# A change to a kernel

A Trainium2 kernel in Tile for eight cores. Each change is traced through the code before it is run; then its result is given, and at the end why.

## The inputs

From the reference program:

~~~python
kernel_name = 'mk_adj_resnorm_d2_adj_512_899bd4'
~~~

The reference program's inputs, by name, type and shape, before any split over the cores:

~~~text
x: bfloat16 [32, 512, 512]
adj: bfloat16 [512, 512]
L0_gnn_weight: bfloat16 [512, 512]
L0_gnn_bias: bfloat16 [512]
L1_gnn_w_qkv: bfloat16 [512, 1536]
L1_gnn_w_proj: bfloat16 [512, 512]
L1_gnn_b_proj: bfloat16 [512]
L1_gnn_ln_gamma: bfloat16 [512]
L1_gnn_ln_beta: bfloat16 [512]
~~~

## The kernel

This version passes the check below.

~~~python
import concourse.bass as bass
from concourse import mybir
from concourse.masks import make_identity
BF = mybir.dt.bfloat16
F32 = mybir.dt.float32
AF = mybir.ActivationFunctionType
OP = mybir.AluOpType
P = 128
D = 512
NT = 4
NB = 4
H = 8
HD = 64
EPS = 1e-5
def input_shard_spec():
    return {"x": (("core_a", "core_b", "hbm"), None, None)}
def kernel(tc, ins, outs):
    nc = tc.nc
    x, adj = ins["x"], ins["adj"]
    out = outs[0]
    PS = bass.MemoryType.PSUM
    from contextlib import ExitStack
    with ExitStack() as es:
        const = es.enter_context(tc.tile_pool(name="const", bufs=1))
        work = es.enter_context(tc.tile_pool(name="work", bufs=2))
        prob = es.enter_context(tc.tile_pool(name="prob", bufs=3))
        small = es.enter_context(tc.tile_pool(name="small", bufs=4))
        recvp = es.enter_context(tc.tile_pool(name="recv", bufs=1))
        work1 = es.enter_context(tc.tile_pool(name="work1", bufs=1))
        ps_s = es.enter_context(tc.tile_pool(name="ps_s", bufs=2, space=PS))
        ps_o = es.enter_context(tc.tile_pool(name="ps_o", bufs=1, space=PS))
        ps_g = es.enter_context(tc.tile_pool(name="ps_g", bufs=2, space=PS))
        ident = const.tile([P, P], BF, name="ident")
        make_identity(nc, ident[:])
        adj_sb = const.tile([P, NT, D], BF, name="adj_sb")
        nc.sync.dma_start(out=adj_sb[:], in_=adj[:, :].rearrange("(t p) m -> p t m", p=P))
        xs = []
        for b in range(NB):
            xt = const.tile([P, NT, D], BF, name=f"x{b}")
            (nc.scalar if b == 0 else nc.sync).dma_start(
                out=xt[:], in_=x[b, :, :].rearrange("(t p) d -> p t d", p=P))
            xs.append(xt)
            if b == 0:
                w0 = const.tile([P, NT, D], BF, name="w0")
                nc.scalar.dma_start(out=w0[:], in_=ins["L0_gnn_weight"][:, :].rearrange("(t p) o -> p t o", p=P))
                wq = const.tile([P, NT, 3 * D], BF, name="wq")
                nc.scalar.dma_start(out=wq[:], in_=ins["L1_gnn_w_qkv"][:, :].rearrange("(t p) o -> p t o", p=P))
                b0 = const.tile([P, D], BF, name="b0")
                nc.sync.dma_start(out=b0[:], in_=ins["L0_gnn_bias"][:].partition_broadcast(P))
        wp = const.tile([P, NT, D], BF, name="wp")
        nc.sync.dma_start(out=wp[:], in_=ins["L1_gnn_w_proj"][:, :].rearrange("(t p) o -> p t o", p=P))
        bp = const.tile([1, D], BF, name="bp")
        nc.sync.dma_start(out=bp[:], in_=ins["L1_gnn_b_proj"][:].unsqueeze(0))
        gam = const.tile([P, D], BF, name="gam")
        nc.sync.dma_start(out=gam[:], in_=ins["L1_gnn_ln_gamma"][:].partition_broadcast(P))
        bet = const.tile([P, D], BF, name="bet")
        nc.sync.dma_start(out=bet[:], in_=ins["L1_gnn_ln_beta"][:].partition_broadcast(P))
        ones_row = const.tile([1, P], BF, name="ones_row")
        nc.vector.memset(ones_row[:], 1.0)
        mhalf = const.tile([P, NT], F32, name="mhalf")
        nc.vector.memset(mhalf[:], -0.5)
        adjT = const.tile([P, NT, D], BF, name="adjT")
        maskT = const.tile([P, NT, D], BF, name="maskT")
        for m in range(NT):
            pt = ps_g.tile([P, NT, P], BF, name="pt", tag="g")
            for n in range(NT):
                nc.tensor.transpose(pt[:, n, :], adj_sb[:, n, m * P:(m + 1) * P], ident[:])
            nc.vector.tensor_copy(adjT[:, m, :], pt[:].rearrange("p n q -> p (n q)"))
            nc.vector.tensor_scalar(maskT[:, m, :], adjT[:, m, :], 0.0, None, OP.not_equal)
        wpc = const.tile([P, NT, D], BF, name="wpc")
        for t in range(NT):
            st = small.tile([P, 6], F32, name="wst")
            nc.vector.bn_stats(st[:], wp[:, t, :])
            mv = small.tile([P, 2], F32, name="wmv")
            nc.vector.bn_aggr(mv[:], st[:])
            nc.vector.tensor_scalar(wpc[:, t, :], wp[:, t, :], mv[:, 0:1], None, OP.subtract)
        bst = small.tile([1, 6], F32, name="bst")
        nc.vector.bn_stats(bst[:], bp[:])
        bmv = small.tile([1, 2], F32, name="bmv")
        nc.vector.bn_aggr(bmv[:], bst[:])
        bpc = const.tile([1, D], BF, name="bpc")
        nc.vector.tensor_scalar(bpc[:], bp[:], bmv[:, 0:1], None, OP.subtract)
        V = [const.tile([P, NT, H, HD + 1], BF, name=f"V{i}") for i in range(2)]
        for i in range(2):
            nc.gpsimd.memset(V[i][:, :, :, HD:HD + 1], 1.0)
        def rstd_of(var, n, name):
            r = small.tile([P, n], F32, name=name)
            nc.gpsimd.tensor_scalar(r[:], var, EPS, None, OP.add)
            nc.gpsimd.tensor_tensor(r[:], r[:], mhalf[:, :n], OP.pow)
            return r
        for b in range(NB):
            xt = xs[b]
            yT = work.tile([P, NT, D], BF, name="yT")
            for d in range(NT):
                pg = ps_g.tile([P, D], F32, name="pg", tag="g")
                for m in range(NT):
                    nc.tensor.matmul(pg[:], xt[:, m, d * P:(d + 1) * P], adjT[:, m, :],
                                     start=(m == 0), stop=(m == NT - 1))
                nc.scalar.copy(yT[:, d, :], pg[:])
            xb = work1.tile([P, NT, D], BF, name="xb")
            x1 = work.tile([P, NT, D], BF, name="x1")
            pre = work.tile([P, NT, D], BF, name="pre")
            mv1 = small.tile([P, NT, 2], F32, name="mv1")
            for n in range(NT):
                nc.gpsimd.tensor_tensor(xb[:, n, :], xt[:, n, :], b0[:], OP.add)
                pg = ps_g.tile([P, D], F32, name="pg", tag="g")
                for d in range(NT):
                    nc.tensor.matmul(pg[:], yT[:, d, n * P:(n + 1) * P], w0[:, d, :],
                                     start=(d == 0), stop=(d == NT - 1))
                nc.vector.tensor_tensor(pre[:, n, :], pg[:], xb[:, n, :], OP.add)
                st = small.tile([P, 6], F32, name="st1")
                nc.vector.bn_stats(st[:], pre[:, n, :])
                nc.vector.bn_aggr(mv1[:, n, :], st[:])
            r1 = rstd_of(mv1[:, :, 1], NT, "r1")
            x1T = work.tile([P, NT, D], BF, name="x1T")
            x1b = work.tile([P, NT, D], BF, name="x1b")
            for n in range(NT):
                nc.gpsimd.tensor_scalar(x1[:, n, :], pre[:, n, :], mv1[:, n, 0:1], r1[:, n:n + 1],
                                        OP.subtract, OP.mult)
                nc.gpsimd.tensor_tensor(x1b[:, n, :], x1[:, n, :], bet[:], OP.add)
            for d in range(NT):
                pt = ps_g.tile([P, NT, P], BF, name="pt", tag="g")
                for n in range(NT):
                    nc.tensor.transpose(pt[:, n, :], x1[:, n, d * P:(d + 1) * P], ident[:])
                nc.vector.tensor_copy(x1T[:, d, :], pt[:].rearrange("p n q -> p (n q)"))
            qT = work.tile([P, NT, D], BF, name="qT")
            kT = work.tile([P, NT, D], BF, name="kT")
            v = V[b % 2]
            for j in range(NT):
                for dst, off, eng in ((qT, 0, 0), (kT, D, 1)):
                    pg = ps_g.tile([P, D], F32, name="pg", tag="g")
                    for d in range(NT):
                        nc.tensor.matmul(pg[:], wq[:, d, off + j * P: off + (j + 1) * P], x1T[:, d, :],
                                         start=(d == 0), stop=(d == NT - 1))
                    if eng == 0:
                        nc.scalar.copy(dst[:, j, :], pg[:])
                    else:
                        nc.vector.tensor_copy(dst[:, j, :], pg[:])
            for n in range(NT):
                pg = ps_g.tile([P, D], F32, name="pg", tag="g")
                for d in range(NT):
                    nc.tensor.matmul(pg[:], x1T[:, d, n * P:(n + 1) * P], wq[:, d, 2 * D:3 * D],
                                     start=(d == 0), stop=(d == NT - 1))
                nc.scalar.copy(v[:, n, :, 0:HD], pg[:].rearrange("p (h e) -> p h e", h=H))
            O = work1.tile([P, NT, H, HD], BF, name="O")
            for j in range(NT):
                pr = prob.tile([P, NT, 2, D], BF, name="pr")
                for k in range(NT):
                    ps = ps_s.tile([P, 2, D], F32, name="ps")
                    for e in range(2):
                        nc.tensor.matmul(ps[:, e, :], kT[e * HD:(e + 1) * HD, j, k * P:(k + 1) * P],
                                         qT[e * HD:(e + 1) * HD, j, :], start=True, stop=True)
                    nc.scalar.activation(pr[:, k, :, :], ps[:], AF.Exp, scale=HD ** -0.5)
                    nc.vector.tensor_tensor(
                        pr[:, k, :, :], pr[:, k, :, :],
                        maskT[:, k, :].unsqueeze(1).to_broadcast([P, 2, D]), OP.mult)
                po = ps_o.tile([P, 2, D], F32, name="po")
                pov = po[:, :, 0:NT * (HD + 1)].rearrange("p e (q c) -> p e q c", q=NT)
                for e in range(2):
                    for q in range(NT):
                        for k in range(NT):
                            nc.tensor.matmul(pov[:, e, q, :], pr[:, k, e, q * P:(q + 1) * P],
                                             v[:, k, 2 * j + e, :], start=(k == 0), stop=(k == NT - 1))
                rd = small.tile([P, 2, NT], F32, name="rd")
                nc.vector.reciprocal(rd[:], pov[:, :, :, HD])
                nc.vector.tensor_tensor(
                    O[:, :, 2 * j:2 * j + 2, :].rearrange("p q e c -> p e q c"),
                    pov[:, :, :, 0:HD],
                    rd[:].unsqueeze(3).to_broadcast([P, 2, NT, HD]), OP.mult)
            OT = work1.tile([P, NT, D], BF, name="OT")
            for j in range(NT):
                pt = ps_g.tile([P, NT, P], BF, name="pt", tag="g")
                for q in range(NT):
                    nc.tensor.transpose(pt[:, q, :], O[:, q, 2 * j:2 * j + 2, :].rearrange("p e c -> p (e c)"), ident[:])
                nc.vector.tensor_copy(OT[:, j, :], pt[:].rearrange("p n q -> p (n q)"))
            z = work1.tile([P, NT, D], BF, name="z")
            res = work.tile([P, NT, D], BF, name="res")
            mv2 = small.tile([P, NT, 2], F32, name="mv2")
            for q in range(NT):
                pg = ps_g.tile([P, D], F32, name="pg", tag="g")
                for j in range(NT):
                    nc.tensor.matmul(pg[:], OT[:, j, q * P:(q + 1) * P], wpc[:, j, :],
                                     start=(j == 0), stop=False)
                nc.tensor.matmul(pg[:], ones_row[:], bpc[:], start=False, stop=True)
                st = small.tile([P, 6], F32, name="st2")
                nc.vector.bn_stats(st[:], pg[:])
                mva = small.tile([P, 2], F32, name="mva")
                nc.vector.bn_aggr(mva[:], st[:])
                ra = rstd_of(mva[:, 1:2], 1, "ra")
                p1 = work.tile([P, D], BF, name="p1")
                nc.vector.tensor_tensor(p1[:], pg[:], gam[:], OP.mult)
                p2 = work.tile([P, D], BF, name="p2")
                nc.vector.scalar_tensor_tensor(p2[:], p1[:], ra[:, 0:1], pg[:], OP.mult, OP.add)
                nc.gpsimd.tensor_tensor(z[:, q, :], p2[:], x1b[:, q, :], OP.add)
                st = small.tile([P, 6], F32, name="st3")
                nc.vector.bn_stats(st[:], z[:, q, :])
                nc.vector.bn_aggr(mv2[:, q, :], st[:])
            r2 = rstd_of(mv2[:, :, 1], NT, "r2")
            for q in range(NT):
                nc.gpsimd.tensor_scalar(res[:, q, :], z[:, q, :], mv2[:, q, 0:1], r2[:, q:q + 1],
                                        OP.subtract, OP.mult)
            every = recvp.tile([P, 8, NT * D], BF, name="every")
            with tc.collective(replica_groups=[list(range(8))], shared_outs=[every[:]], sems=1) as cc:
                (recv,) = cc.sems
                inc = cc.remote_dma_broadcast_einops(every[:], res[:].rearrange("p t d -> p (t d)"),
                                                     remote_sem=recv, repeat="R p f -> S p R f")
                cc.wait_inc(recv, inc, acquire=[every[:]])
            ov = out[:, :, :].rearrange("(r b) (t p) d -> b p r t d", b=NB, p=P)
            for r in range(8):
                nc.sync.dma_start(out=ov[b, :, r], in_=every[:, r, :].rearrange("p (t d) -> p t d", t=NT))
~~~

## The check

Each version is built for the chip and then run in the instruction-level simulator with its race detector on. The run must end, and the outputs must be finite and agree with the reference within bounds. A version can fail by a data race, a semaphore race, a deadlock, NaN or inf, wrong values, a read of memory that it has not written, or a refusal by the build. The simulator fills memory that was never written with NaN and refuses most reads of bytes that still belong to an earlier tile. Tile gives a tile its slot at its first write; tiles of one tag take their slots in the order in which the code first writes them, while other ready work may be reordered; a deadlock over slots is found when the kernel is built. The race detector takes semaphore waits and drains, with what follows from them, as order. Queue order serves between TensorE's matmuls and transposes, except in the row-tile case below; on another engine it does not order a compute instruction's write after an earlier compute instruction's read, whatever the distance. It also counts as data races, when nothing orders them, two engines on one PSUM bank and 32-partition quadrant, reads included; two matmuls from different row tiles of one tiling mode into one bank and quadrant; and two Pool instructions in which different Q7 cores both read or both write the same 16 partitions, the cores being counted from each operand's start partition. A wait on an engine's compute instruction covers its earlier compute instructions. Most reads of SBUF or PSUM bytes last written under another tensor's name are refused, padding included.

## Change 1, to the kernel above

~~~diff
--- before.py
+++ after.py
@@ -1,3 +1,4 @@
+from contextlib import ExitStack
 import concourse.bass as bass
 from concourse import mybir
 from concourse.masks import make_identity
@@ -5,6 +6,7 @@
 F32 = mybir.dt.float32
 AF = mybir.ActivationFunctionType
 OP = mybir.AluOpType
+ET = mybir.EngineType
 P = 128
 D = 512
 NT = 4
@@ -19,14 +21,13 @@
     x, adj = ins["x"], ins["adj"]
     out = outs[0]
     PS = bass.MemoryType.PSUM
-    from contextlib import ExitStack
     with ExitStack() as es:
         const = es.enter_context(tc.tile_pool(name="const", bufs=1))
         work = es.enter_context(tc.tile_pool(name="work", bufs=2))
+        work1 = es.enter_context(tc.tile_pool(name="work1", bufs=1))
         prob = es.enter_context(tc.tile_pool(name="prob", bufs=3))
-        small = es.enter_context(tc.tile_pool(name="small", bufs=4))
+        small = es.enter_context(tc.tile_pool(name="small", bufs=6))
         recvp = es.enter_context(tc.tile_pool(name="recv", bufs=1))
-        work1 = es.enter_context(tc.tile_pool(name="work1", bufs=1))
         ps_s = es.enter_context(tc.tile_pool(name="ps_s", bufs=2, space=PS))
         ps_o = es.enter_context(tc.tile_pool(name="ps_o", bufs=1, space=PS))
         ps_g = es.enter_context(tc.tile_pool(name="ps_g", bufs=2, space=PS))
@@ -55,10 +56,14 @@
         nc.sync.dma_start(out=gam[:], in_=ins["L1_gnn_ln_gamma"][:].partition_broadcast(P))
         bet = const.tile([P, D], BF, name="bet")
         nc.sync.dma_start(out=bet[:], in_=ins["L1_gnn_ln_beta"][:].partition_broadcast(P))
+        es.enter_context(tc.manual_schedule(engines={ET.PE, ET.Activation, ET.DVE, ET.Pool}))
         ones_row = const.tile([1, P], BF, name="ones_row")
         nc.vector.memset(ones_row[:], 1.0)
         mhalf = const.tile([P, NT], F32, name="mhalf")
         nc.vector.memset(mhalf[:], -0.5)
+        V = [const.tile([P, NT, H, HD + 1], BF, name=f"V{i}") for i in range(2)]
+        for i in range(2):
+            nc.gpsimd.memset(V[i][:, :, :, HD:HD + 1], 1.0)
         adjT = const.tile([P, NT, D], BF, name="adjT")
         maskT = const.tile([P, NT, D], BF, name="maskT")
         for m in range(NT):
@@ -66,145 +71,210 @@
             for n in range(NT):
                 nc.tensor.transpose(pt[:, n, :], adj_sb[:, n, m * P:(m + 1) * P], ident[:])
             nc.vector.tensor_copy(adjT[:, m, :], pt[:].rearrange("p n q -> p (n q)"))
-            nc.vector.tensor_scalar(maskT[:, m, :], adjT[:, m, :], 0.0, None, OP.not_equal)
         wpc = const.tile([P, NT, D], BF, name="wpc")
-        for t in range(NT):
-            st = small.tile([P, 6], F32, name="wst")
-            nc.vector.bn_stats(st[:], wp[:, t, :])
-            mv = small.tile([P, 2], F32, name="wmv")
-            nc.vector.bn_aggr(mv[:], st[:])
-            nc.vector.tensor_scalar(wpc[:, t, :], wp[:, t, :], mv[:, 0:1], None, OP.subtract)
-        bst = small.tile([1, 6], F32, name="bst")
-        nc.vector.bn_stats(bst[:], bp[:])
-        bmv = small.tile([1, 2], F32, name="bmv")
-        nc.vector.bn_aggr(bmv[:], bst[:])
         bpc = const.tile([1, D], BF, name="bpc")
-        nc.vector.tensor_scalar(bpc[:], bp[:], bmv[:, 0:1], None, OP.subtract)
-        V = [const.tile([P, NT, H, HD + 1], BF, name=f"V{i}") for i in range(2)]
-        for i in range(2):
-            nc.gpsimd.memset(V[i][:, :, :, HD:HD + 1], 1.0)
-        def rstd_of(var, n, name):
-            r = small.tile([P, n], F32, name=name)
+        def late_setup():
+            for m in range(NT):
+                nc.vector.tensor_scalar(maskT[:, m, :], adjT[:, m, :], 0.0, None, OP.not_equal)
+        def centre_proj():
+            for t in range(NT):
+                st = small.tile([P, 6], F32, name="wst")
+                nc.vector.bn_stats(st[:], wp[:, t, :])
+                mv = small.tile([P, 2], F32, name="wmv")
+                nc.vector.bn_aggr(mv[:], st[:])
+                nc.vector.tensor_scalar(wpc[:, t, :], wp[:, t, :], mv[:, 0:1], None, OP.subtract)
+            bst = small.tile([1, 6], F32, name="bst")
+            nc.vector.bn_stats(bst[:], bp[:])
+            bmv = small.tile([1, 2], F32, name="bmv")
+            nc.vector.bn_aggr(bmv[:], bst[:])
+            nc.vector.tensor_scalar(bpc[:], bp[:], bmv[:, 0:1], None, OP.subtract)
+        def rstd_of(var, name):
+            r = small.tile([P, 1], F32, name=name)
             nc.gpsimd.tensor_scalar(r[:], var, EPS, None, OP.add)
-            nc.gpsimd.tensor_tensor(r[:], r[:], mhalf[:, :n], OP.pow)
+            nc.gpsimd.tensor_tensor(r[:], r[:], mhalf[:, :1], OP.pow)
             return r
-        for b in range(NB):
+        T = {}
+        def pre_units(b):
             xt = xs[b]
             yT = work.tile([P, NT, D], BF, name="yT")
-            for d in range(NT):
+            x1 = work.tile([P, NT, D], BF, name="x1")
+            x1T = work.tile([P, NT, D], BF, name="x1T")
+            x1b = work.tile([P, NT, D], BF, name="x1b")
+            qT = work.tile([P, NT, D], BF, name="qT")
+            kT = work.tile([P, NT, D], BF, name="kT")
+            v = V[b % 2]
+            T[b] = dict(x1b=x1b, qT=qT, kT=kT, v=v)
+            xb = work1.tile([P, NT, D], BF, name="xb")
+            def u_y(d):
                 pg = ps_g.tile([P, D], F32, name="pg", tag="g")
                 for m in range(NT):
                     nc.tensor.matmul(pg[:], xt[:, m, d * P:(d + 1) * P], adjT[:, m, :],
                                      start=(m == 0), stop=(m == NT - 1))
                 nc.scalar.copy(yT[:, d, :], pg[:])
-            xb = work1.tile([P, NT, D], BF, name="xb")
-            x1 = work.tile([P, NT, D], BF, name="x1")
-            pre = work.tile([P, NT, D], BF, name="pre")
-            mv1 = small.tile([P, NT, 2], F32, name="mv1")
-            for n in range(NT):
-                nc.gpsimd.tensor_tensor(xb[:, n, :], xt[:, n, :], b0[:], OP.add)
+                nc.gpsimd.tensor_tensor(xb[:, d, :], xt[:, d, :], b0[:], OP.add)
+            def u_w(n):
                 pg = ps_g.tile([P, D], F32, name="pg", tag="g")
                 for d in range(NT):
                     nc.tensor.matmul(pg[:], yT[:, d, n * P:(n + 1) * P], w0[:, d, :],
                                      start=(d == 0), stop=(d == NT - 1))
-                nc.vector.tensor_tensor(pre[:, n, :], pg[:], xb[:, n, :], OP.add)
+                pre = work.tile([P, D], BF, name="pre")
+                nc.vector.tensor_tensor(pre[:], pg[:], xb[:, n, :], OP.add)
                 st = small.tile([P, 6], F32, name="st1")
-                nc.vector.bn_stats(st[:], pre[:, n, :])
-                nc.vector.bn_aggr(mv1[:, n, :], st[:])
-            r1 = rstd_of(mv1[:, :, 1], NT, "r1")
-            x1T = work.tile([P, NT, D], BF, name="x1T")
-            x1b = work.tile([P, NT, D], BF, name="x1b")
-            for n in range(NT):
-                nc.gpsimd.tensor_scalar(x1[:, n, :], pre[:, n, :], mv1[:, n, 0:1], r1[:, n:n + 1],
-                                        OP.subtract, OP.mult)
+                nc.vector.bn_stats(st[:], pre[:])
+                mv1 = small.tile([P, 2], F32, name="mv1")
+                nc.vector.bn_aggr(mv1[:], st[:])
+                r1 = rstd_of(mv1[:, 1:2], "r1")
+                nc.vector.tensor_scalar(x1[:, n, :], pre[:], mv1[:, 0:1], r1[:, 0:1], OP.subtract, OP.mult)
                 nc.gpsimd.tensor_tensor(x1b[:, n, :], x1[:, n, :], bet[:], OP.add)
-            for d in range(NT):
+            def u_t(n):
                 pt = ps_g.tile([P, NT, P], BF, name="pt", tag="g")
-                for n in range(NT):
-                    nc.tensor.transpose(pt[:, n, :], x1[:, n, d * P:(d + 1) * P], ident[:])
-                nc.vector.tensor_copy(x1T[:, d, :], pt[:].rearrange("p n q -> p (n q)"))
-            qT = work.tile([P, NT, D], BF, name="qT")
-            kT = work.tile([P, NT, D], BF, name="kT")
-            v = V[b % 2]
-            for j in range(NT):
-                for dst, off, eng in ((qT, 0, 0), (kT, D, 1)):
-                    pg = ps_g.tile([P, D], F32, name="pg", tag="g")
-                    for d in range(NT):
-                        nc.tensor.matmul(pg[:], wq[:, d, off + j * P: off + (j + 1) * P], x1T[:, d, :],
-                                         start=(d == 0), stop=(d == NT - 1))
-                    if eng == 0:
-                        nc.scalar.copy(dst[:, j, :], pg[:])
-                    else:
-                        nc.vector.tensor_copy(dst[:, j, :], pg[:])
-            for n in range(NT):
+                for d in range(NT):
+                    nc.tensor.transpose(pt[:, d, :], x1[:, n, d * P:(d + 1) * P], ident[:])
+                nc.vector.tensor_copy(x1T[:, :, n * P:(n + 1) * P], pt[:])
+            def u_qk(j, which):
+                pg = ps_g.tile([P, D], F32, name="pg", tag="g")
+                off = which * D + j * P
+                for d in range(NT):
+                    nc.tensor.matmul(pg[:], wq[:, d, off: off + P], x1T[:, d, :],
+                                     start=(d == 0), stop=(d == NT - 1))
+                nc.scalar.copy((kT if which else qT)[:, j, :], pg[:])
+            def u_v(n):
                 pg = ps_g.tile([P, D], F32, name="pg", tag="g")
                 for d in range(NT):
                     nc.tensor.matmul(pg[:], x1T[:, d, n * P:(n + 1) * P], wq[:, d, 2 * D:3 * D],
                                      start=(d == 0), stop=(d == NT - 1))
                 nc.scalar.copy(v[:, n, :, 0:HD], pg[:].rearrange("p (h e) -> p h e", h=H))
-            O = work1.tile([P, NT, H, HD], BF, name="O")
-            for j in range(NT):
-                pr = prob.tile([P, NT, 2, D], BF, name="pr")
+            a = [lambda d=d: u_y(d) for d in range(NT)] + [lambda n=n: u_w(n) for n in range(NT)]
+            c = [lambda n=n: u_t(n) for n in range(NT)]
+            c += [lambda: u_qk(0, 0), lambda: u_qk(0, 1), lambda: u_qk(1, 0), lambda: u_qk(1, 1)]
+            c += [lambda n=n: u_v(n) for n in range(NT)]
+            c += [lambda: u_qk(2, 0), lambda: u_qk(2, 1), lambda: u_qk(3, 0), lambda: u_qk(3, 1)]
+            return a, c
+        def post_units(b):
+            OT = work1.tile([P, NT, D], BF, name="OT")
+            res = work.tile([P, NT, D], BF, name="res")
+            def u_ot(q):
+                O = T[b]["O"]
+                pt = ps_g.tile([P, NT, P], BF, name="pt", tag="g")
+                for j in range(NT):
+                    nc.tensor.transpose(pt[:, j, :], O[:, q, 2 * j:2 * j + 2, :].rearrange("p e c -> p (e c)"),
+                                        ident[:])
+                nc.vector.tensor_copy(OT[:, :, q * P:(q + 1) * P], pt[:])
+            def u_pr(q):
+                x1b = T[b]["x1b"]
+                pg = ps_g.tile([P, D], F32, name="pg", tag="g")
+                for j in range(NT):
+                    nc.tensor.matmul(pg[:], OT[:, j, q * P:(q + 1) * P], wpc[:, j, :],
+                                     start=(j == 0), stop=False)
+                nc.tensor.matmul(pg[:], ones_row[:], bpc[:], start=False, stop=True)
+                junk = work.tile([P, D], BF, name="junk")
+                ssq = small.tile([P, 1], F32, name="ssq")
+                nc.scalar.activation(junk[:], pg[:], AF.Square, scale=D ** -0.5, accum_out=ssq[:])
+                ra = rstd_of(ssq[:], "ra")
+                w = work.tile([P, D], BF, name="w")
+                nc.gpsimd.tensor_scalar(w[:], gam[:], ra[:, 0:1], 1.0, OP.mult, OP.add)
+                p1 = work.tile([P, D], BF, name="p1")
+                nc.vector.tensor_tensor(p1[:], pg[:], w[:], OP.mult)
+                z = work.tile([P, D], BF, name="z")
+                nc.gpsimd.tensor_tensor(z[:], p1[:], x1b[:, q, :], OP.add)
+                st = small.tile([P, 6], F32, name="st3")
+                nc.vector.bn_stats(st[:], z[:])
+                mv2 = small.tile([P, 2], F32, name="mv2")
+                nc.vector.bn_aggr(mv2[:], st[:])
+                r2 = rstd_of(mv2[:, 1:2], "r2")
+                nc.vector.tensor_scalar(res[:, q, :], z[:], mv2[:, 0:1], r2[:, 0:1], OP.subtract, OP.mult)
+            def gather():
+                every = recvp.tile([P, 8, NT * D], BF, name="every")
+                with tc.collective(replica_groups=[list(range(8))], shared_outs=[every[:]], sems=1) as cc:
+                    (recv,) = cc.sems
+                    inc = cc.remote_dma_broadcast_einops(every[:], res[:].rearrange("p t d -> p (t d)"),
+                                                         remote_sem=recv, repeat="R p f -> S p R f")
+                    cc.wait_inc(recv, inc, acquire=[every[:]])
+                ov = out[:, :, :].rearrange("(r b) (t p) d -> b p r t d", b=NB, p=P)
+                for r in range(8):
+                    nc.sync.dma_start(out=ov[b, :, r], in_=every[:, r, :].rearrange("p (t d) -> p t d", t=NT))
+            return [lambda: u_ot(0), lambda: u_ot(1), lambda: u_pr(0), lambda: u_ot(2), lambda: u_pr(1),
+                    lambda: u_ot(3), lambda: u_pr(2), lambda: (u_pr(3), gather())]
+        S = {}
+        PR = {}
+        PO = {}
+        G = NB * 16
+        def s_mm(g):
+            b, s = divmod(g, 16)
+            j, k = divmod(s, 4)
+            qT, kT = T[b]["qT"], T[b]["kT"]
+            ps = ps_s.tile([P, 2, D], F32, name="ps")
+            for e in range(2):
+                nc.tensor.matmul(ps[:, e, :], kT[e * HD:(e + 1) * HD, j, k * P:(k + 1) * P],
+                                 qT[e * HD:(e + 1) * HD, j, :], start=True, stop=True)
+            S[g] = ps
+        def s_exp(g):
+            j4, k = divmod(g, 4)
+            if k == 0:
+                PR[j4] = prob.tile([P, NT, 2, D], BF, name="pr")
+            pr = PR[j4]
+            nc.scalar.activation(pr[:, k, :, :], S.pop(g)[:], AF.Exp, scale=HD ** -0.5)
+            if k % 2 == 1:
+                nc.vector.tensor_tensor(
+                    pr[:, k - 1:k + 1, :, :], pr[:, k - 1:k + 1, :, :],
+                    maskT[:, k - 1:k + 1, :].unsqueeze(2).to_broadcast([P, 2, 2, D]), OP.mult)
+        def pv(g):
+            j4, q = divmod(g - 5, 4)
+            if j4 < 0 or j4 >= NB * 4:
+                return
+            b, j = divmod(j4, 4)
+            v = T[b]["v"]
+            pr = PR[j4]
+            if q == 0:
+                PO[j4] = ps_o.tile([P, 2, D], F32, name="po")
+            pov = PO[j4][:, :, 0:NT * (HD + 1)].rearrange("p e (q c) -> p e q c", q=NT)
+            for e in range(2):
                 for k in range(NT):
-                    ps = ps_s.tile([P, 2, D], F32, name="ps")
-                    for e in range(2):
-                        nc.tensor.matmul(ps[:, e, :], kT[e * HD:(e + 1) * HD, j, k * P:(k + 1) * P],
-                                         qT[e * HD:(e + 1) * HD, j, :], start=True, stop=True)
-                    nc.scalar.activation(pr[:, k, :, :], ps[:], AF.Exp, scale=HD ** -0.5)
-                    nc.vector.tensor_tensor(
-                        pr[:, k, :, :], pr[:, k, :, :],
-                        maskT[:, k, :].unsqueeze(1).to_broadcast([P, 2, D]), OP.mult)
-                po = ps_o.tile([P, 2, D], F32, name="po")
-                pov = po[:, :, 0:NT * (HD + 1)].rearrange("p e (q c) -> p e q c", q=NT)
-                for e in range(2):
-                    for q in range(NT):
-                        for k in range(NT):
-                            nc.tensor.matmul(pov[:, e, q, :], pr[:, k, e, q * P:(q + 1) * P],
-                                             v[:, k, 2 * j + e, :], start=(k == 0), stop=(k == NT - 1))
+                    nc.tensor.matmul(pov[:, e, q, :], pr[:, k, e, q * P:(q + 1) * P],
+                                     v[:, k, 2 * j + e, :], start=(k == 0), stop=(k == NT - 1))
+            if q == NT - 1:
+                if j == 0:
+                    T[b]["O"] = work1.tile([P, NT, H, HD], BF, name="O")
+                O = T[b]["O"]
                 rd = small.tile([P, 2, NT], F32, name="rd")
                 nc.vector.reciprocal(rd[:], pov[:, :, :, HD])
                 nc.vector.tensor_tensor(
                     O[:, :, 2 * j:2 * j + 2, :].rearrange("p q e c -> p e q c"),
                     pov[:, :, :, 0:HD],
                     rd[:].unsqueeze(3).to_broadcast([P, 2, NT, HD]), OP.mult)
-            OT = work1.tile([P, NT, D], BF, name="OT")
-            for j in range(NT):
-                pt = ps_g.tile([P, NT, P], BF, name="pt", tag="g")
-                for q in range(NT):
-                    nc.tensor.transpose(pt[:, q, :], O[:, q, 2 * j:2 * j + 2, :].rearrange("p e c -> p (e c)"), ident[:])
-                nc.vector.tensor_copy(OT[:, j, :], pt[:].rearrange("p n q -> p (n q)"))
-            z = work1.tile([P, NT, D], BF, name="z")
-            res = work.tile([P, NT, D], BF, name="res")
-            mv2 = small.tile([P, NT, 2], F32, name="mv2")
-            for q in range(NT):
-                pg = ps_g.tile([P, D], F32, name="pg", tag="g")
-                for j in range(NT):
-                    nc.tensor.matmul(pg[:], OT[:, j, q * P:(q + 1) * P], wpc[:, j, :],
-                                     start=(j == 0), stop=False)
-                nc.tensor.matmul(pg[:], ones_row[:], bpc[:], start=False, stop=True)
-                st = small.tile([P, 6], F32, name="st2")
-                nc.vector.bn_stats(st[:], pg[:])
-                mva = small.tile([P, 2], F32, name="mva")
-                nc.vector.bn_aggr(mva[:], st[:])
-                ra = rstd_of(mva[:, 1:2], 1, "ra")
-                p1 = work.tile([P, D], BF, name="p1")
-                nc.vector.tensor_tensor(p1[:], pg[:], gam[:], OP.mult)
-                p2 = work.tile([P, D], BF, name="p2")
-                nc.vector.scalar_tensor_tensor(p2[:], p1[:], ra[:, 0:1], pg[:], OP.mult, OP.add)
-                nc.gpsimd.tensor_tensor(z[:, q, :], p2[:], x1b[:, q, :], OP.add)
-                st = small.tile([P, 6], F32, name="st3")
-                nc.vector.bn_stats(st[:], z[:, q, :])
-                nc.vector.bn_aggr(mv2[:, q, :], st[:])
-            r2 = rstd_of(mv2[:, :, 1], NT, "r2")
-            for q in range(NT):
-                nc.gpsimd.tensor_scalar(res[:, q, :], z[:, q, :], mv2[:, q, 0:1], r2[:, q:q + 1],
-                                        OP.subtract, OP.mult)
-            every = recvp.tile([P, 8, NT * D], BF, name="every")
-            with tc.collective(replica_groups=[list(range(8))], shared_outs=[every[:]], sems=1) as cc:
-                (recv,) = cc.sems
-                inc = cc.remote_dma_broadcast_einops(every[:], res[:].rearrange("p t d -> p (t d)"),
-                                                     remote_sem=recv, repeat="R p f -> S p R f")
-                cc.wait_inc(recv, inc, acquire=[every[:]])
-            ov = out[:, :, :].rearrange("(r b) (t p) d -> b p r t d", b=NB, p=P)
-            for r in range(8):
-                nc.sync.dma_start(out=ov[b, :, r], in_=every[:, r, :].rearrange("p (t d) -> p t d", t=NT))
+        a0, c0 = pre_units(0)
+        for u in a0:
+            u()
+        late_setup()
+        for u in c0[:8]:
+            u()
+        carry = c0[8:]
+        s_mm(0)
+        for b in range(NB):
+            fill = list(carry)
+            carry = []
+            if b == 0:
+                fill.append(centre_proj)
+            a, c = pre_units(b + 1) if b + 1 < NB else ([], [])
+            fill += a
+            if b > 0:
+                fill += post_units(b - 1)
+            fill += c
+            n = len(fill)
+            done = 0
+            for s in range(16):
+                g = 16 * b + s
+                if s < 15:
+                    s_mm(g + 1)
+                s_exp(g)
+                tgt = (n * (s + 1) + 15) // 16
+                while done < tgt:
+                    fill[done]()
+                    done += 1
+                pv(g)
+            if b + 1 < NB:
+                s_mm(16 * (b + 1))
+        for g in range(G, G + 5):
+            pv(g)
+        for u in post_units(NB - 1):
+            u()
~~~

### Trace

1. Hunks in order.
 - Imports: `ExitStack` moves, `ET` is new.
 - Pools: `work1` moves; `small` goes from 4 to 6 bufs.
 - `tc.manual_schedule(engines={ET.PE, ET.Activation, ET.DVE, ET.Pool})` is entered after the loads; `V` and its ones columns are made earlier.
 - Setup: `maskT` goes to `late_setup`, `wpc`/`bpc` to `centre_proj`; `rstd_of` becomes one column wide.
 - `pre_units`: per-row LayerNorm in units; tags yT, x1, x1T, x1b, qT, kT (work, 2 slots), xb (work1, 1), pre now [P, D], PSUM tag g.
 - `post_units`: OT, res, junk, w, p1, z; a Square with `accum_out`; the collective kept.
 - `s_mm`, `s_exp`, `pv`: attention over g = 0..63, with PV five steps behind; tags ps, pr, po, O, rd.
 - Driver: prologue for batch 0, then `fill` interleaved over 16 steps per batch.

2. PSUM and small pools. ps is 2 tiles × 4 KiB = 4 banks, po 4 KiB = 2 banks, g 2 banks: 8 in all, the PSUM limit, and unchanged. `small` grows by two slots of a few bytes per partition per tag, which is slight. Space closes.

3. New arithmetic. `wpc` and `bpc` are centred along the output axis, so each projection row has mean zero. `activation(junk[:], pg[:], AF.Square, scale=D ** -0.5, accum_out=ssq[:])` sums pg²/512, which is the variance. `w` = gam·ra + 1, hence pg·w = pg·gam·ra + pg, as the old `scalar_tensor_tensor` gave. The Pool operands gam, ra, p1 and x1b are all in SBUF; no Pool instruction reads `pg`. This closes.

4. The one-slot and rotating attention tiles.
 - ps: `s_mm(g + 1)` comes before `s_exp(g)`, except at a batch's last step, where it comes after; either way ps(g+1) needs ps(g-1), which was read at `s_exp(g - 1)`. Two slots serve.
 - pr: pr(j4) is first written at g = 4·j4. The third-previous one, pr(j4-3), has its last PV at g = 4(j4-3)+8 = 4·j4-4, earlier. Three slots serve.
 - po: PV for j4 ends at g = 4·j4+8, and po(j4+1) starts at g = 4·j4+9. One slot serves, since the reciprocal and multiply are emitted in the last unit.

5. Batch 0, by hand. The prologue runs a0 (8 units), `late_setup`, and c0[:8] (four u_t, then q/k for j = 0, 1); then `s_mm(0)`. For b = 0, `fill` = 8 carried + centre_proj + 8 of a(1) + 16 of c(1) = 33. `s_mm(8)` at s = 7 needs u_qk(2, ·), carried units 4 and 5; after s = 6 the target is (33·7+15)//16 = 15, so they are done. `pv(5)` needs v, units 0..3; after s = 5 the target is 13. Closes. x1b(0) was written in the prologue and x1b(1) is written here, one slot each.

6. Batch 1. `carry` is empty after b = 0, so `fill` = a(2), 8 units, + post(0), 8, + c(2), 16 = 32, two per step. a(2) is at s = 0..3, post(0) at s = 4..7, c(2) from s = 8. u_w(0) of batch 2 is unit 4, at s = 2.

7. Does any two-slot tile of batch 2 displace something that post(0) still needs? Its yT, x1 and x1T successors follow the last reads of batch 0, which fell in the prologue and batch 0. qT(2) and kT(2) come in c(2), after batch 0's scores. x1b differs. u_w(0) of batch 2 issues `nc.gpsimd.tensor_tensor(x1b[:, n, :], x1[:, n, :], bet[:], OP.add)`, the first write of the third x1b tile. `work` has `bufs=2`, so the slots hold x1b(0) and x1b(1). The new tile must take x1b(0)'s slot.

8. When is x1b(0) released? A release depends on all accessors of the tile. Its last ones are in post(0): `nc.gpsimd.tensor_tensor(z[:], p1[:], x1b[:, q, :], OP.add)`, in u_pr(0..3), at units 10, 12, 14 and 15, s = 5..7. They come after unit 4 in code order. Both the blocked write and the reads that would free it are Pool instructions.

9. Could the reads be hoisted? With free scheduling, other ready work might be reordered past the blocked write. Here `manual_schedule` names `ET.Pool` with the other compute engines, and its body is not printed; by its name and engine set it keeps each listed engine in code order. The Trainium skill (PSUM page) also says that the ScalarE, VectorE and GpSimd queues are strict FIFO, so nothing passes the write later. Then the x1b(2) write waits for the release of x1b(0), the release waits for the z additions of post(0), and they stand behind that write on Pool. This is a cycle over slots, found when the kernel is built.

10. Is x1b(1) an alternative slot? It is read by post(1), in batch 2's `fill`, later still. No slot frees. The cycle holds on every run of these loops.

11. The remaining places: is O complete when post(0) reads it? After s = 3 the target is (128+15)//16 = 8, after s = 4 it is 175//16 = 10. So at s = 4 (g = 20), u_ot(0) and u_ot(1) run inside the `while`, before `pv(20)`. `pv(20)` has g - 5 = 15, so j4 = 3, q = 3: the call that writes O heads 6 and 7. `nc.tensor.transpose(pt[:, j, :], O[:, q, 2 * j:2 * j + 2, :]...)` at j = 3 thus reads columns of O(0) that no instruction has yet written in code order. This is a second fault, a read of unwritten bytes.

12. Batch 3 repeats it more strongly: `fill` = post(2) alone, 8 units, target 1 at s = 0, so u_ot(0) runs before `pv(48)`, (48-5) = 43, j4 = 10, which is j = 2 of batch 2. Heads 4 to 7 are unwritten there.

13. V: v(2) is V[0], and u_v(2) is in c(2), units 20 to 23, s = 10 and 11. The last PV on batch 0 is at g = 20, s = 4. Closed by that order. O(1) is first written at g = 24, s = 8, after u_ot(3) of batch 0 at s = 6; one slot serves.

14. Weighing. The unwritten read of O is a fault only when the program is executed. The x1b cycle precedes it in code (s = 2 against s = 4) and is met during the build's slot allocation. It rests on the Pool order that `manual_schedule` fixes; were Pool reordered freely, the O read would be the one met. The forecast is a deadlock over x1b's two slots.

Verdict before the run: it deadlocks (chance of passing: 2 in 100).

### Result

The version deadlocked.

~~~text
concourse.bass_interp.DeadlockException: Deadlock detected!
Tile x1b_787 (needed by I-870, InstTensorTensor from kernel.py::128) is waiting for a slot of tag 'x1b' (without tag= or offset=, a tile's tag is its name) of pool 'work' (bufs=2); all of that tag's slots are held by x1b_191, x1b_345.
Tile pt_945 (needed by I-946, InstMatmult from kernel.py::160) is waiting for a slot of tag 'g' of pool 'ps_g' (bufs=2); all of that tag's slots are held by pg_900, pg_916.
If the tiles on a line above must be live at the same time, raise bufs= for their tag or give some of them another tag.
Core 0, ins I-883, InstTensorScalarPtr from kernel.py::93 deadlocked waiting for instruction I-870, InstTensorTensor from kernel.py::128 to start in instruction I-883
Core 0, ins I-884, InstTensorTensor from kernel.py::94 deadlocked waiting for instruction I-883, InstTensorScalarPtr from kernel.py::93 to complete in instruction I-884
Core 0, ins I-885, InstTensorScalarPtr from kernel.py::127 deadlocked waiting for instruction I-884, InstTensorTensor from kernel.py::94 to complete in instruction I-885
Core 0, ins I-886, InstTensorTensor from kernel.py::128 deadlocked waiting for instruction I-885, InstTensorScalarPtr from kernel.py::127 to complete in instruction I-886
Core 0, ins I-886, InstTensorTensor from kernel.py::128 deadlocked waiting for instruction I-884, InstTensorTensor from kernel.py::94 to start in instruction I-886
Core 0, ins I-899, InstTensorTensor from kernel.py::218 deadlocked waiting for instruction I-885, InstTensorScalarPtr from kernel.py::127 to start in instruction I-899
Core 0, ins I-906, InstTensorTensor from kernel.py::121 deadlocked waiting for instruction I-899, InstTensorTensor from kernel.py::218 to start in instruction I-906
Core 0, ins I-908, InstBNStats from kernel.py::123 deadlocked waiting for instruction I-906, InstTensorTensor from kernel.py::121 to complete in instruction I-908
[cut]
~~~

## Trying a fix

Steps 7 to 9 found it: I-870 (line 128) is batch 2's first `x1b` write, x1b_787; x1b_191 and x1b_345 hold both slots. pt_945 follows from it. Steps 11 and 12 name the `O` reads, mended too. The message is cut.

~~~diff
--- before.py
+++ after.py
@@ -126,5 +126,4 @@
                 r1 = rstd_of(mv1[:, 1:2], "r1")
                 nc.vector.tensor_scalar(x1[:, n, :], pre[:], mv1[:, 0:1], r1[:, 0:1], OP.subtract, OP.mult)
-                nc.gpsimd.tensor_tensor(x1b[:, n, :], x1[:, n, :], bet[:], OP.add)
             def u_t(n):
                 pt = ps_g.tile([P, NT, P], BF, name="pt", tag="g")
@@ -132,4 +131,5 @@
                     nc.tensor.transpose(pt[:, d, :], x1[:, n, d * P:(d + 1) * P], ident[:])
                 nc.vector.tensor_copy(x1T[:, :, n * P:(n + 1) * P], pt[:])
+                nc.gpsimd.tensor_tensor(x1b[:, n, :], x1[:, n, :], bet[:], OP.add)
             def u_qk(j, which):
                 pg = ps_g.tile([P, D], F32, name="pg", tag="g")
@@ -256,5 +256,5 @@
             if b == 0:
                 fill.append(centre_proj)
-            a, c = pre_units(b + 1) if b + 1 < NB else ([], [])
+            a, c = pre_units(b + 1) if b + 1 < NB else ([lambda: None] * 8, [lambda: None] * 16)
             fill += a
             if b > 0:
@@ -268,9 +268,9 @@
                     s_mm(g + 1)
                 s_exp(g)
+                pv(g)
                 tgt = (n * (s + 1) + 15) // 16
                 while done < tgt:
                     fill[done]()
                     done += 1
-                pv(g)
             if b + 1 < NB:
                 s_mm(16 * (b + 1))
~~~

`x1b` is now written from unit 16, after `u_pr(3)` at unit 15, with no added space. `pv(g)` first completes `O` at s = 4 before `u_ot(0)`. The empty units give batch 3 32 units too, so `u_ot(3)` runs at s = 6, before `O(3)` takes the one slot at s = 8. For `pv(5)`, 11 units are done, `u_v` included. The unseen risk is the collective under `manual_schedule`; the other slot waits point backwards in code. Chance of passing: 85 in 100.

The patched version passed the check.

The pass confirms the four hunks together, in the check only and not on a chip; none was tested alone. The patch cures the fault. It gives up the early `x1b` additions between the `u_w` units, and in batch 3 the spread of `post_units(2)` over all 16 steps, now s = 4 to 7. The forecast's "from unit 16" holds for batches 1 and 2; in batch 0 `u_t(0)` is unit 17. The collective's order under `manual_schedule` gave no error.

## Why change 1 failed

The deciding rule comes from the message: a new tile waits until a slot of its tag is released, while later Pool instructions, in the code order that `manual_schedule` fixes, wait for the blocked one to start. Before the change the same tag had two slots too, but in code order a batch finished reading its `x1b` before the next batch wrote one.

The second fault, which no run showed, has another rule: a tile must be read after its writer in code. The old loop finished all four `j` of `O` before its transposes.

On a chip. The build stops while the instructions are being ordered, so no program exists and nothing reaches a chip.

The trace in hindsight. The forecast was right. Steps 7, 8 and 10 decided it: third `x1b` tile, two slots, readers later on Pool. The result settles the doubt in step 9, which rested on the unprinted body of `manual_schedule`: the message shows the Pool instruction I-883 waiting for the blocked I-870 to start. The `z` additions that would free x1b_191 are not identified in the printed part; that they stand behind I-870 is read from the code.

Step 13 is false in two places. In batch 1, c(2) starts at unit 16 with four `u_t` and four `u_qk`, so its `u_v` calls are units 24 to 27, s = 12 and 13, not units 20 to 23; the order after g = 20 still holds. Its "one slot serves" for `O` was checked for batch 1 and fails in batch 3: `fill` there has 8 units, so `u_ot(3)` of batch 2 comes at s = 10, after `O(3)` is first written at g = 56, s = 8. Step 14 is therefore false where it says that with Pool reordered freely the `O` read would be the one met: with the other engines still in code order, `O(3)` waits for `u_ot(3)`, which stands on TensorE behind the matmuls of `pv(57)`, and these need the `po` slot that the blocked `O(3)` write must free. The build would stop there first. The patched version keeps one slot and brings `u_ot(3)` to s = 6 with its 24 empty units.

The second fault, steps 11 and 12, was never met in a run. The patched version orders it away: `pv(g)` stands ahead of the `while`, so `pv(20)`, `pv(36)` and `pv(52)` precede the `u_ot(0)` of their step.

To carry over. When batches are interleaved under a fixed engine order, count for each tile tag how many batches are live at the first write of the newest tile, and check that the reads which free the oldest slot do not wait for that write, through data, through another slot or behind it in an engine's order. Reads that come earlier in code are safe as long as the other slot waits point backwards in code too; later ones need this check. Count the last batch separately, since its shorter list of units is paced differently.
